# A change to a kernel

A Trainium2 kernel in Tile. Each change is traced through the code before it is run; then its result is given, and at the end why.

## The inputs

The reference program's inputs, by name, type and shape:

~~~text
x: float32 [8, 256, 512]
ctx_2048: float32 [8, 256, 512]
L0_xattn_Wq: float32 [512, 512]
L0_xattn_Wk: float32 [128, 512]
L0_xattn_Wv: float32 [128, 512]
L0_xattn_Wfc: float32 [512, 512]
L0_xattn_bfc: float32 [512]
L0_ffn_gate_weight: float32 [8, 512]
L0_ffn_gate_w: float32 [8, 352, 512]
L0_ffn_up_w: float32 [8, 352, 512]
L0_ffn_down_w: float32 [8, 512, 352]
L0_ffn_sh_gate_w: float32 [704, 512]
L0_ffn_sh_up_w: float32 [704, 512]
L0_ffn_sh_down_w: float32 [512, 704]
~~~

## The kernel

This version passes the check below.

~~~python
from contextlib import ExitStack
import concourse.bass as bass
import concourse.tile as tile
from concourse import mybir
from concourse.masks import make_identity
from concourse._compat import with_exitstack
F32 = mybir.dt.float32
I32 = mybir.dt.int32
ENG = mybir.EngineType
AF = mybir.ActivationFunctionType
ALU = mybir.AluOpType
AX = mybir.AxisListType
P = 128
B, S, D = 8, 256, 512
NT = B * S
NTT = NT // P
NC = D // P
QC = S // P
H, KVH, HD = 32, 8, 16
GH = H // KVH
NG = KVH // 4
KA = HD + 1
N_EXP, F = 8, 352
FS = 704
SCH = [(5, FS - 5 * P)] + [(k, P) for k in range(5)]
FCH = [(0, 128), (128, 128), (256, 96)]
TB = 512
NTB = NT // TB
TOP_K = 2
S_R = NT + P
N_TILE = TOP_K * NT // P - 1 + N_EXP
N_RUN = N_TILE - 2
N_PLAN = N_TILE - N_EXP
W = 528
W_ID = D + N_EXP
EPS = 1e-5
PSUM = bass.MemoryType.PSUM
LAG = 4
UNITS = 8
DEEP = 4
@with_exitstack
def xattn_ffn(
    ctx: ExitStack,
    tc: tile.TileContext,
    x: bass.AP,
    ctxT: bass.AP,
    wq: bass.AP,
    wkv: bass.AP,
    wfc: bass.AP,
    bfc: bass.AP,
    wgate: bass.AP,
    wsg: bass.AP,
    wsd: bass.AP,
    wgu: bass.AP,
    wd: bass.AP,
    out: bass.AP,
):
    nc = tc.nc
    ctx.enter_context(tc.manual_schedule(engines={ENG.PE, ENG.Activation, ENG.DVE, ENG.SP}))
    keep = ctx.enter_context(tc.tile_pool(name="keep", bufs=1))
    dram = ctx.enter_context(tc.tile_pool(name="dram", bufs=1, space=bass.MemoryType.DRAM))
    ps_m = ctx.enter_context(tc.tile_pool(name="ps_m", bufs=3, space=PSUM))
    right = ctx.enter_context(ExitStack())
    left = ctx.enter_context(ExitStack())
    ident = keep.tile([P, P], F32, name="ident")
    make_identity(nc, ident)
    t_exp = keep.tile([P, N_PLAN], I32, name="t_exp")
    t_row = keep.tile([P, N_PLAN], I32, name="t_row")
    t_one = keep.tile([P, N_PLAN, N_EXP], F32, name="t_one")
    t_all = keep.tile([P, 1], I32, name="t_all")
    t_end = keep.tile([P, N_EXP], I32, name="t_end")
    blank = dram.tile([P, W], F32, name="blank")
    rows = dram.tile([N_EXP * S_R + P, W], F32, name="rows")
    feed = Shared(right, tc, ps_m, wsg, wsd, out)
    tail = attention(
        left, tc, ps_m, feed, x, ctxT, wq, wkv, wfc, bfc, wgate, out, ident,
        rows, t_exp, t_row, t_one, t_all, t_end, blank,
    )
    left.close()
    routed(ctx, tc, ps_m, wgu, wd, ident, rows, t_exp, t_row, t_one, t_all, t_end, blank, out, tail, right)
class Shared:
    TOTAL = (11 + 2 * 3) * 1.72
    def __init__(self, ph, tc, ps_m, wsg, wsd, out):
        self.nc, self.ps_m, self.wsg, self.wsd, self.out = tc.nc, ps_m, wsg, wsd, out
        wp = ph.enter_context(tc.tile_pool(name="wsh", bufs=1, side="right"))
        self.sums = ph.enter_context(tc.tile_pool(name="sums", bufs=2, side="right"))
        act = ph.enter_context(tc.tile_pool(name="act", bufs=1, side="right"))
        self.work = ph.enter_context(tc.tile_pool(name="sg", bufs=2, side="right"))
        self.gu = {
            k: wp.tile([P, NC, 2 * n if n == P else P], F32, name=f"gu_w{k}") for k, n in SCH
        }
        self.down = wp.tile([P, len(SCH), D], F32, name="down")
        self.hT, self.acc = {}, {}
        self.act = act.tile([P, len(SCH), S], F32, name="act")
        self.nc.gpsimd.memset(self.act[SCH[0][1] :, SCH[0][0]], 0.0)
    def load(self):
        nc = self.nc
        for k, n in SCH:
            nc.sync.dma_start(self.gu[k], self.wsg[:, :, 2 * P * k : 2 * P * k + 2 * n])
            yield
        nc.sync.dma_start(self.down, self.wsd)
        yield
    def pieces(self, b):
        nc, ps_m = self.nc, self.ps_m
        hT = self.hT.pop(b)
        act = self.act
        for k, n in SCH:
            ps = ps_m.tile([P, 2, S], F32, tag="m", name=f"gu{b}_{k}")
            for i in range(2 if n == P else 1):
                for c in range(NC):
                    nc.tensor.matmul(
                        ps[:, i],
                        lhsT=self.gu[k][:, c, i * P : (i + 1) * P],
                        rhs=hT[:, c],
                        start=(c == 0),
                        stop=(c == NC - 1),
                    )
                if i == 0 and n == P:
                    yield 1.72, True, 0
            gate, up = ps[:n, 0], ps[:, 1] if n == P else ps[n:, 0]
            sg = self.work.tile([P, S], F32, tag="sg", name=f"sg{b}_{k}")
            nc.scalar.activation(sg[:n], gate, AF.Tanh, scale=0.5)
            nc.vector.scalar_tensor_tensor(sg[:n], sg[:n], 1.0, gate, ALU.add, ALU.mult)
            nc.vector.scalar_tensor_tensor(act[:n, k], sg[:n], 0.5, up, ALU.mult, ALU.mult)
            yield 1.72, False, 0
        acc = self.acc.pop(b)
        for q in range(QC):
            ps = ps_m.tile([P, D], F32, tag="m", name=f"o{b}_{q}")
            for i, (k, n) in enumerate(SCH):
                nc.tensor.matmul(
                    ps,
                    lhsT=act[:, k, q * P : (q + 1) * P],
                    rhs=self.down[:, k],
                    start=(i == 0),
                    stop=(i == len(SCH) - 1),
                )
                if i in (1, 3):
                    yield 1.72, True, 0
            nc.vector.tensor_add(acc[q], ps, acc[q])
            t0 = (b * QC + q) * P
            nc.sync.dma_start(self.out[t0 : t0 + P, :], acc[q])
            yield 1.72, False, 0
class Stage:
    def __init__(self, pieces, total, start, due, *after, urgent=False):
        self.pieces, self.total, self.start, self.due = pieces, total, start, due
        self.after, self.urgent = after, urgent
        self.cost, self.over, self.open, self.rest, self.free = 0.0, False, False, 0.0, False
    def step(self):
        piece = next(self.pieces, None)
        if piece is None:
            self.over, self.open, self.free = True, False, False
            return 0.0
        cost, self.open, self.rest, *free = piece
        self.free = bool(free)
        self.cost += cost
        return cost
    def may(self):
        return all(s.over for s in self.after)
    def ready(self):
        return self.rest <= 0 and self.may()
    def ahead(self, now):
        return self.cost / self.total - (now - self.start) / (self.due - self.start)
class Gate:
    over = False
class Others:
    def __init__(self):
        self.stages, self.open, self.cuts = [], [], 0
    def add(self, *stage, **kind):
        s = Stage(*stage, **kind)
        self.stages.append(s)
        return s
    def passed(self, cost, but=None):
        for s in self.stages:
            if s is not but:
                s.rest -= cost
    def step(self, s):
        if self.open and s is not self.open[-1]:
            if s.urgent and not self.open[-1].urgent and self.cuts < 2:
                self.cuts += 1
            else:
                s = self.open[-1]
        cost = s.step()
        self.passed(cost, s)
        if s in self.open:
            self.open.remove(s)
        if s.open:
            self.open.append(s)
        if not self.open:
            self.cuts = 0
        if s.over:
            self.stages.remove(s)
        return cost
    def free(self):
        for s in self.stages[:]:
            while s.free and s.ready():
                s.step()
                if s.over:
                    self.stages.remove(s)
    def fill(self, now, least, most, warm=None):
        done = 0.0
        while done < most:
            self.free()
            some = [s for s in self.stages if s.ready()]
            if some:
                s = min(some, key=lambda s: s.ahead(now))
                if done >= least and s.ahead(now) > 0:
                    break
                done += self.step(s)
            elif warm and done < least:
                warm()
                self.passed(0.44)
                done += 0.44
            else:
                break
        self.free()
    def finish(self, s):
        while not s.over:
            self.free()
            if s.over:
                break
            some = [t for t in self.stages if t.ready()]
            if s.ready():
                self.step(s)
            elif some:
                self.step(min(some, key=lambda t: t.ahead(t.due)))
            else:
                some = [t for t in self.stages if t.may()]
                t = min(some, key=lambda t: t.rest)
                self.passed(t.rest)
                self.step(t)
class Copies:
    def __init__(self, nc):
        self.by = {"ACT": nc.scalar.copy, "DVE": nc.vector.tensor_copy}
        self.free = "ACT"
    def __call__(self, dst, src):
        self.by[self.free](dst, src)
def alone(tc, dma):
    tc.declare_no_dep(dma, group="rows", reason="no two of them write the same row")
    tc.add_to_no_dep_group("rows", dma)
def routed(ctx, tc, ps_m, wgu, wd, ident, rows, t_exp, t_row, t_one, t_all, t_end, blank, out, tail, right):
    nc = tc.nc
    weights = ctx.enter_context(tc.tile_pool(name="weights", bufs=1, reuse_waits="tile"))
    early = ctx.enter_context(tc.tile_pool(name="early", bufs=2, reuse_waits="tile"))
    ps_g = ctx.enter_context(tc.tile_pool(name="ps_g", bufs=2, space=PSUM, reuse_waits="tile"))
    ps_y = ctx.enter_context(tc.tile_pool(name="ps_y", bufs=1, space=PSUM, reuse_waits="tile"))
    wgu_all = weights.tile([P, N_EXP, NC, 2 * F], F32, name="wgu_all")
    wd_all = weights.tile([P, N_EXP, len(FCH), D], F32, name="wd_all")
    because = "worked out on the chip, at most N_EXP - 1 and N_EXP * S_R"
    def value(table, i, engine, top):
        return nc.values_load(
            table[0:1, i : i + 1],
            engines=(engine,),
            min_val=0,
            max_val=top,
            skip_runtime_bounds_check_because=because,
        )
    def up_weights(e):
        nc.sync.dma_start(wgu_all[:, e], wgu[e])
    def down_weights(e):
        nc.sync.dma_start(wd_all[:, e], wd[e])
    xs, xTs, acts, aTs, exps, w1s, ids = {}, {}, {}, {}, {}, {}, {}
    def load(i):
        first = i * S_R if i < N_EXP else value(t_row, i - N_EXP, ENG.SP, N_EXP * S_R)
        xs[i] = early.tile([P, W], F32, tag="xs", bufs=3, name=f"xs{i}")
        nc.sync.dma_start(xs[i], rows[bass.ds(first, P), :])
    def turn(i):
        row = xs.pop(i)
        ps = ps_m.tile([P, NC, P], F32, tag="m", name=f"rx{i}")
        for c in range(NC):
            nc.tensor.transpose(ps[:, c], row[:, c * P : (c + 1) * P], ident)
        xTs[i] = early.tile([P, NC, P], F32, tag="xT", name=f"rxT{i}")
        nc.scalar.copy(xTs[i], ps)
        w1s[i] = early.tile([P, 1], F32, tag="w1", bufs=5, name=f"rw1_{i}")
        if i < N_EXP:
            nc.vector.tensor_copy(w1s[i], row[:, D + i : D + i + 1])
        else:
            wt = early.tile([P, N_EXP], F32, tag="wt", name=f"rw{i}")
            nc.vector.tensor_mul(wt, row[:, D : D + N_EXP], t_one[:, i - N_EXP])
            nc.vector.tensor_reduce(w1s[i], wt, AX.X, ALU.add)
        ids[i] = early.tile([P, 1], I32, tag="id", bufs=6, name=f"rid{i}")
        nc.vector.tensor_copy(ids[i], row[:, W_ID : W_ID + 1].bitcast(I32))
    def up(i):
        e = exps[i] = i if i < N_EXP else value(t_exp, i - N_EXP, ENG.PE, N_EXP - 1)
        gu = [ps_g.tile([P, F], F32, tag=f"g{k}", name=f"rg{i}_{k}") for k in range(2)]
        xT = xTs.pop(i)
        for k in range(2):
            for c in range(NC):
                w = wgu_all[:, bass.ds(e, 1), c, k * F : (k + 1) * F]
                nc.tensor.matmul(
                    gu[k],
                    lhsT=xT[:, c],
                    rhs=w.rearrange("p o f -> p (o f)"),
                    start=(c == 0),
                    stop=(c == NC - 1),
                )
        sg = work.tile([P, F], F32, tag="sg", name=f"rsg{i}")
        nc.scalar.activation(sg, gu[0], AF.Silu)
        acts[i] = work.tile([P, F], F32, tag="act", name=f"ract{i}")
        nc.vector.tensor_mul(acts[i], gu[1], sg)
    def turn_act(i):
        a = acts.pop(i)
        ps = ps_m.tile([P, len(FCH), P], F32, tag="m", name=f"ra{i}")
        for fc, (f0, fn) in enumerate(FCH):
            nc.tensor.transpose(ps[:fn, fc], a[:, f0 : f0 + fn], ident)
        aT = aTs[i] = work.tile([P, len(FCH), P], F32, tag="aT", name=f"raT{i}")
        nc.vector.tensor_copy(aT[:, :2], ps[:, :2])
        nc.vector.tensor_copy(aT[: FCH[2][1], 2], ps[: FCH[2][1], 2])
    def down(i):
        e = exps.pop(i)
        o = ps_y.tile([P, D], F32, tag="y", name=f"ro{i}")
        aT = aTs.pop(i)
        for fc, (_, fn) in enumerate(FCH):
            w = wd_all[:fn, bass.ds(e, 1), fc]
            nc.tensor.matmul(
                o,
                lhsT=aT[:fn, fc],
                rhs=w.rearrange("p o d -> p (o d)"),
                start=(fc == 0),
                stop=(fc == len(FCH) - 1),
            )
        y = work.tile([P, D], F32, tag="y", bufs=3, name=f"ry{i}")
        nc.vector.tensor_scalar(y, o, w1s.pop(i), None, ALU.mult)
        nc.gpsimd.indirect_dma_start(
            out=out,
            out_offset=bass.IndirectOffsetOnAxis(ap=ids.pop(i), axis=0),
            in_=y,
            in_offset=None,
            compute_op=ALU.add,
        )
    up_weights(0)
    down_weights(0)
    for i in range(3):
        load(i)
    for e in (1, 2):
        up_weights(e)
        down_weights(e)
    for e in range(N_EXP):
        to = value(t_end, e, ENG.SP, N_EXP * S_R)
        alone(tc, nc.sync.dma_start(rows[bass.ds(to, P), :], blank).ins)
    while tail.cost < 0.8 * tail.total:
        tail.step()
    turn(0)
    while not tail.over:
        tail.step()
    right.close()
    work = ctx.enter_context(
        tc.tile_pool(name="rwork", bufs=2, side="right", reuse_waits="tile")
    )
    def run(tiles):
        a, n = tiles[0], tiles[-1] + 1
        for i in range(a, n + 1):
            if a + 3 <= i + 2 < n:
                load(i + 2)
            if i + 3 < N_EXP:
                up_weights(i + 3)
                down_weights(i + 3)
            if i + 1 < n:
                turn(i + 1)
            if i < n:
                up(i)
            if a < i:
                down(i - 1)
            if i < n:
                turn_act(i)
    run(range(N_RUN))
    filled = nc.values_load(
        t_all[0:1, 0:1],
        min_val=0,
        max_val=N_PLAN,
        skip_runtime_bounds_check_because=because,
    )
    with tc.If(filled > N_RUN - N_EXP):
        for i in range(N_RUN, min(N_RUN + 3, N_TILE)):
            load(i)
        turn(N_RUN)
        run(range(N_RUN, N_TILE))
def attention(
    ph, tc, ps_m, feed, x, ctxT, wq, wkv, wfc, bfc, wgate, out, ident,
    rows, t_exp, t_row, t_one, t_all, t_end, blank,
):
    nc = tc.nc
    cp = ph.enter_context(tc.tile_pool(name="aconst", bufs=1))
    p1 = ph.enter_context(tc.tile_pool(name="p1", bufs=1))
    p2 = ph.enter_context(tc.tile_pool(name="p2", bufs=2))
    p3 = ph.enter_context(tc.tile_pool(name="p3", bufs=DEEP))
    small = ph.enter_context(tc.tile_pool(name="small", bufs=2))
    late = ph.enter_context(tc.tile_pool(name="late", bufs=1))
    ps_s = ph.enter_context(tc.tile_pool(name="ps_s", bufs=1, space=PSUM))
    ps_av = ph.enter_context(tc.tile_pool(name="ps_av", bufs=1, space=PSUM))
    nc.scalar.preload_act_table_set("exp_and_others")
    before = late.tile([P, P], F32, name="before")
    ones = late.tile([P, P], F32, name="ones")
    nc.gpsimd.memset(ones, 1.0)
    nc.gpsimd.affine_select(
        out=before,
        in_=ones,
        compare_op=ALU.is_gt,
        fill=0.0,
        base=0,
        pattern=[[1, P]],
        channel_multiplier=-1,
    )
    numbers = late.tile([P, N_EXP + NTT], I32, name="numbers")
    nc.gpsimd.iota(numbers[:, :N_EXP], pattern=[[S_R, N_EXP]], base=0, channel_multiplier=0)
    nc.gpsimd.iota(numbers[:, N_EXP:], pattern=[[P, NTT]], base=0, channel_multiplier=1)
    first = late.tile([P, N_EXP], F32, name="first")
    nc.vector.tensor_copy(first, numbers[:, :N_EXP])
    count = late.tile([P, N_EXP], F32, name="count")
    nc.gpsimd.memset(count, 0.0)
    empty = late.tile([P, W], F32, name="empty")
    nc.gpsimd.memset(empty, 0.0)
    nc.gpsimd.iota(
        empty[:, W_ID : W_ID + 1].bitcast(I32), pattern=[[0, 1]], base=NT, channel_multiplier=1
    )
    mhalf = late.tile([P, QC], F32, name="mhalf")
    nc.gpsimd.memset(mhalf, -0.5)
    lower = late.tile([P, N_EXP, N_EXP], F32, name="lower")
    nc.gpsimd.memset(lower, 1.0)
    nc.gpsimd.affine_select(
        out=lower,
        in_=lower,
        compare_op=ALU.is_gt,
        fill=0.0,
        base=0,
        pattern=[[1, N_EXP], [-1, N_EXP]],
        channel_multiplier=0,
    )
    nms = {}
    vs = [cp.tile([P, QC, KVH, 32], F32, name=f"v{i}") for i in range(DEEP)]
    for i, t in enumerate(vs):
        (nc.gpsimd if i else nc.vector).memset(t, 1.0)
    kTs = [cp.tile([P, NG, S], F32, name=f"kT{i}") for i in range(DEEP)]
    for i, t in enumerate(kTs):
        (nc.gpsimd if i else nc.vector).memset(t, 1.0)
    def load_tiles(pool, b, key, bufs):
        tiles = []
        for q in range(QC):
            t = pool.tile([P, D], F32, tag=f"{key}{q}", bufs=bufs, name=f"{key}{b}_{q}")
            nc.sync.dma_start(t, x[(b * QC + q) * P : (b * QC + q + 1) * P, :])
            tiles.append(t)
        return tiles
    def load_batch(b):
        xt = load_tiles(p2, b, "x", 2)
        cT = p2.tile([P, NC, S], F32, tag="cT", name=f"cT{b}")
        nc.sync.dma_start(cT, ctxT[b])
        return xt, cT
    loaded = {0: load_batch(0)}
    wkv_sb = cp.tile([P, NC, 2 * KVH * HD], F32, name="wkv_sb")
    nc.scalar.dma_start(wkv_sb, wkv)
    wq_sb = cp.tile([P, NC, D], F32, name="wq_sb")
    nc.sync.dma_start(wq_sb, wq)
    loaded[1] = load_batch(1)
    bfc_sb = cp.tile([P, D], F32, name="bfc_sb")
    wg_sb = cp.tile([P, NC, 32], F32, name="wg_sb")
    nc.gpsimd.memset(wg_sb, 0.0)
    chunks = cp.tile([P, N_EXP], F32, name="chunks")
    nc.gpsimd.memset(chunks, 0.0)
    for c in range(NC):
        nc.gpsimd.affine_select(
            out=chunks,
            in_=chunks,
            compare_op=ALU.not_equal,
            fill=1.0,
            base=-32 * c,
            pattern=[[-1, N_EXP]],
            channel_multiplier=1,
        )
    wfc_sb = cp.tile([P, NC, D], F32, name="wfc_sb")
    def moments(mv, tile_, q, key):
        st = small.tile([P, 6], F32, tag="st", name=f"st{key}_{q}")
        nc.vector.bn_stats(st, tile_)
        nc.vector.bn_aggr(mv[:, q], st)
    def deviation(mv, b, key):
        rstd = small.tile([P, QC], F32, tag=f"rstd{key}", name=f"rstd{key}{b}")
        nc.vector.tensor_scalar(rstd, mv[:, :, 1], EPS, None, ALU.add)
        nc.gpsimd.tensor_tensor(rstd, rstd, mhalf, ALU.pow)
        return rstd
    def centred(dst, src, mv, rstd, q):
        nc.vector.tensor_scalar(
            dst, src, mv[:, q, 0:1], rstd[:, q : q + 1], ALU.subtract, ALU.mult
        )
    def transposed(row, dst, name):
        ps = ps_m.tile([P, NC, P], F32, tag="m", name=name)
        for c in range(NC):
            nc.tensor.transpose(ps[:, c], row[:, c * P : (c + 1) * P], ident)
        copy(dst, ps)
    copy = Copies(nc)
    qTs, os_, to_route = {}, {}, {}
    def project(b):
        xt, cT = loaded.pop(b)
        mv = small.tile([P, QC, 2], F32, tag="mva", name=f"mva{b}")
        for q in range(QC):
            moments(mv, xt[q], q, f"a{b}")
        rstd = deviation(mv, b, "a")
        yield 0, False, 2.0, True
        for q in range(QC):
            centred(xt[q], xt[q], mv, rstd, q)
        yield 0, False, 0
        v, kT = vs[b % DEEP], kTs[b % DEEP]
        ps = ps_m.tile([P, 2 * S], F32, tag="m", name=f"pkv{b}")
        for c in range(NC):
            nc.tensor.matmul(
                ps[:, :S],
                lhsT=wkv_sb[:, c, : KVH * HD],
                rhs=cT[:, c],
                start=(c == 0),
                stop=(c == NC - 1),
            )
        yield 1.72, True, 0
        for kc in range(QC):
            for c in range(NC):
                nc.tensor.matmul(
                    ps[:, S + kc * P : S + (kc + 1) * P],
                    lhsT=cT[:, c, kc * P : (kc + 1) * P],
                    rhs=wkv_sb[:, c, KVH * HD :],
                    start=(c == 0),
                    stop=(c == NC - 1),
                )
        k = p1.tile([P, S], F32, tag="k", name=f"k{b}")
        copy(k, ps[:, :S])
        copy(
            v[:, :, :, :HD], ps[:, S:].rearrange("p (q g d) -> p q g d", q=QC, d=HD)
        )
        for g in range(KVH):
            G, r = divmod(g, 4)
            dma = nc.scalar if b == 0 and G else nc.sync
            dma.dma_start(kT[32 * r : 32 * r + HD, G], k[g * HD : (g + 1) * HD])
        yield 1.72, False, 0
        xT = p1.tile([P, NC, S], F32, tag="xT", name=f"xT{b}")
        for q in range(QC):
            transposed(xt[q], xT[:, :, q * P : (q + 1) * P], f"tx{b}_{q}")
            yield 0.44, False, 0.8
        if b + 2 < B:
            loaded[b + 2] = load_batch(b + 2)
        qT = qTs[b] = p3.tile([P, NG, GH, S], F32, tag="qT", name=f"qT{b}")
        q = p1.tile([P, NG, 2, S], F32, tag="q", name=f"q{b}")
        for G in range(NG):
            ps = ps_m.tile([P, 2, S], F32, tag="m", name=f"pq{b}_{G}")
            for i in range(2):
                part = slice((2 * G + i) * P, (2 * G + i + 1) * P)
                for c in range(NC):
                    nc.tensor.matmul(
                        ps[:, i],
                        lhsT=wq_sb[:, c, part],
                        rhs=xT[:, c],
                        start=(c == 0),
                        stop=(c == NC - 1),
                    )
                if i == 0:
                    yield 1.72, True, 0
            copy(q[:, G], ps)
            done = slice(G, G + 1) if b == 0 else slice(0, NG if G == NG - 1 else 0)
            for i in range(2):
                for r in range(4):
                    if done.stop:
                        (nc.scalar if b == 0 and i else nc.sync).dma_start(
                            qT[32 * r : 32 * r + HD, done, i::2],
                            q[(4 * i + r) * HD : (4 * i + r + 1) * HD, done],
                        )
            yield 1.72, False, 0
    def unit(k):
        b, k = divmod(k, UNITS)
        G, k = divmod(k, UNITS // NG)
        return b, G, k // QC * 2, k % QC
    def maxima(k):
        b, G, j0, qc = unit(k)
        qT, kT = qTs[b], kTs[b % DEEP]
        ps = ps_s.tile([P, 4, 2, S], F32, tag="s", name=f"s1_{b}_{G}_{qc}_{j0}")
        for j in range(2):
            for r in range(4):
                band = slice(32 * r, 32 * r + HD)
                nc.tensor.matmul(
                    ps[:, r, j],
                    lhsT=qT[band, G, j0 + j, qc * P : (qc + 1) * P],
                    rhs=kT[band, G],
                    start=True,
                    stop=True,
                )
        if qc == 0:
            nms[b, G, j0] = small.tile([P, QC, 4, 2], F32, tag="nm", bufs=3, name=f"nm{b}_{G}_{j0}")
        nc.vector.tensor_reduce(nms[b, G, j0][:, qc], ps, AX.X, ALU.max, negate=True)
    def place(k):
        b, G, j0, _ = unit(k)
        nm = nms.pop((b, G, j0))
        ps = ps_m.tile([P, S], F32, tag="m", name=f"tn{b}_{G}_{j0}")
        for qc in range(QC):
            nc.tensor.transpose(
                ps[: 2 * 4, qc * P : (qc + 1) * P], nm[:, qc].rearrange("p r j -> p (r j)"), ident
            )
        row = small.tile([2 * 4, S], F32, tag="nmT", bufs=1, name=f"nmT{b}_{G}_{j0}")
        nc.scalar.copy(row, ps[: 2 * 4])
        under = qTs[b].rearrange("(r x) g j s -> r x g j s", x=32)[:, HD, G, j0 : j0 + 2]
        nc.scalar.dma_start(under, row)
    def weights(k):
        b, G, j0, kc = unit(k)
        if k % UNITS == 0:
            os_[b] = p2.tile([P, NC, S], F32, tag="o", name=f"o{b}")
        qT, kT = qTs[b], kTs[b % DEEP]
        ps = ps_s.tile([P, 4, 2, S], F32, tag="s", name=f"s2_{b}_{G}_{kc}_{j0}")
        for r in range(4):
            band = slice(32 * r, 32 * r + KA)
            nc.tensor.matmul(
                ps[:, r],
                lhsT=kT[band, G, kc * P : (kc + 1) * P],
                rhs=qT[band, G, j0 : j0 + 2],
                start=True,
                stop=True,
            )
        ex = p2.tile([P, 4, 2, S], F32, tag="ex", name=f"ex{b}_{G}_{kc}_{j0}")
        nc.scalar.activation(ex, ps, AF.Exp, scale=HD**-0.5)
        return ex
    avs = {}
    def values(k, ex):
        b, G, j0, kc = unit(k)
        if kc == 0:
            avs[k] = ps_av.tile([P, 2, S], F32, tag="av", name=f"av{b}_{G}_{j0}")
        av = avs[k - kc]
        for r in range(4):
            nc.tensor.matmul(
                av[32 * r : 32 * r + 32],
                lhsT=vs[b % DEEP][:, kc, 4 * G + r],
                rhs=ex[:, r],
                start=(kc == 0),
                stop=(kc == QC - 1),
            )
        if kc == QC - 1:
            divide(b, G, j0, avs.pop(k - kc))
    def divide(b, G, j0, av):
        turned = p2.tile([P, 2, S // 32, 32], F32, tag="avt", name=f"avt{b}_{G}_{j0}")
        nc.vector.transpose(
            turned.rearrange("p j a m -> p (j a m)"), av.rearrange("p j s -> p (j s)")
        )
        rec = small.tile([P, 2, S // 32, 1], F32, tag="rec", name=f"rec{b}_{G}_{j0}")
        nc.vector.reciprocal(rec, turned[:, :, :, HD : HD + 1])
        both = p2.tile([P, S // 32, 2, HD], F32, tag="both", name=f"both{b}_{G}_{j0}")
        nc.vector.tensor_mul(
            both.rearrange("p a j d -> p j a d"),
            turned[:, :, :, :HD],
            rec.to_broadcast([P, 2, S // 32, HD]),
        )
        nc.vector.transpose(
            os_[b][:, G * 2 + j0 // 2], both.rearrange("p a j d -> p (a j d)")
        )
    def close(b):
        acc = feed.acc[b] = load_tiles(feed.sums, b, "acc", 2)
        for q in range(QC):
            nc.gpsimd.tensor_add(acc[q], acc[q], bfc_sb)
        o = os_.pop(b)
        yield 0, False, 2.4
        mv = small.tile([P, QC, 2], F32, tag="mvf", name=f"mvf{b}")
        for qc in range(QC):
            ps = ps_m.tile([P, D], F32, tag="m", name=f"fc{b}_{qc}")
            for c in range(NC):
                nc.tensor.matmul(
                    ps,
                    lhsT=o[:, c, qc * P : (qc + 1) * P],
                    rhs=wfc_sb[:, c],
                    start=(c == 0),
                    stop=(c == NC - 1),
                )
                if c == 1:
                    yield 1.72, True, 0
            nc.vector.tensor_add(acc[qc], ps, acc[qc])
            moments(mv, acc[qc], qc, f"f{b}")
            if qc == 0:
                yield 1.72, False, 0
        rstd = deviation(mv, b, "f")
        yield 1.72, False, 2.6, True
        n_rows = []
        for qc in range(QC):
            n = small.tile([P, W], F32, tag="row", bufs=4, name=f"lnf{b}_{qc}")
            centred(n[:, :D], acc[qc], mv, rstd, qc)
            n_rows.append(n)
        yield 0, False, 1.6
        hT = feed.hT[b] = feed.sums.tile([P, NC, S], F32, tag="hT", name=f"hT{b}")
        for qc, n in enumerate(n_rows):
            transposed(n, hT[:, :, qc * P : (qc + 1) * P], f"th{b}_{qc}")
            yield 0.44, False, 1.0
        to_route[b] = hT, n_rows
    def ranks(s, n, name):
        shape = [P, QC, n, n]
        mine, other = s.unsqueeze(3).to_broadcast(shape), s.unsqueeze(2).to_broadcast(shape)
        gt = small.tile(shape, F32, tag=f"gt{n}", bufs=1, name=f"gt{name}")
        nc.vector.tensor_tensor(gt, other, mine, ALU.is_gt)
        eq = small.tile(shape, F32, tag=f"eq{n}", bufs=1, name=f"eq{name}")
        nc.vector.tensor_tensor(eq, other, mine, ALU.is_equal)
        nc.vector.tensor_mul(eq, eq, lower[:, :n, :n].unsqueeze(1).to_broadcast(shape))
        nc.vector.tensor_add(gt, gt, eq)
        rank = small.tile([P, QC, n], F32, tag=f"rank{n}", bufs=2, name=f"rank{name}")
        nc.vector.tensor_reduce(rank, gt, AX.X, ALU.add)
        return rank
    def router(b, rest):
        hT, n_rows = to_route.pop(b)
        ps = ps_m.tile([P, S], F32, tag="m", name=f"lc{b}")
        for c in range(NC):
            nc.tensor.matmul(
                ps[32 * c : 32 * c + 32], lhsT=wg_sb[:, c], rhs=hT[:, c], start=True, stop=True
            )
        parts = small.tile([P, S], F32, tag="parts", bufs=1, name=f"parts{b}")
        copy(parts, ps)
        yield 0.6, False, 1.2
        ps = ps_m.tile([P, QC, N_EXP], F32, tag="m", name=f"lg{b}")
        for qc in range(QC):
            nc.tensor.matmul(
                ps[:, qc],
                lhsT=parts[:, qc * P : (qc + 1) * P],
                rhs=chunks,
                start=True,
                stop=True,
            )
        shape = [P, QC, N_EXP]
        top = small.tile([P, QC, 1], F32, tag="top", name=f"top{b}")
        nc.vector.tensor_reduce(top, ps, AX.X, ALU.max)
        s = small.tile(shape, F32, tag="score", name=f"score{b}")
        nc.vector.tensor_tensor(s, ps, top.to_broadcast(shape), ALU.subtract)
        nc.scalar.activation(s, s, AF.Exp)
        yield 0.45, False, 1.5 + rest, True
        total = small.tile([P, QC, 1], F32, tag="total", name=f"total{b}")
        nc.vector.tensor_reduce(total, s, AX.X, ALU.add)
        nc.vector.reciprocal(total, total)
        nc.vector.tensor_mul(s, s, total.to_broadcast(shape))
        pairs = s.rearrange("p q (g e) -> p q g e", e=2)
        best = small.tile([P, QC, 4], F32, tag="best", name=f"best{b}")
        nc.vector.tensor_reduce(best, pairs, AX.X, ALU.max)
        yield 0, False, rest, True
        gr = ranks(best, 4, f"g{b}")
        yield 0, False, rest, True
        gm = small.tile([P, QC, 4], F32, tag="gm", name=f"gm{b}")
        nc.vector.tensor_scalar(gm, gr, 2.0, None, ALU.is_lt)
        nc.vector.tensor_mul(pairs, pairs, gm.unsqueeze(3).to_broadcast([P, QC, 4, 2]))
        yield 0, False, rest, True
        er = ranks(s, N_EXP, f"e{b}")
        sel = small.tile(shape, F32, tag="sel", name=f"sel{b}")
        nc.vector.tensor_scalar(sel, er, float(TOP_K), None, ALU.is_lt)
        nc.vector.tensor_mul(s, s, sel)
        yield 0, False, 3.0
        pos = ps_m.tile([P, 2, QC, N_EXP], F32, tag="m", name=f"pos{b}")
        flat = sel.rearrange("p q e -> p (q e)")
        for k, m in enumerate((before, ones)):
            nc.tensor.matmul(
                pos[:, k].rearrange("p q e -> p (q e)"), lhsT=m, rhs=flat, start=True, stop=True
            )
        place = small.tile(shape, F32, tag="place", name=f"place{b}")
        for qc in range(QC):
            nc.vector.tensor_add(place[:, qc], count, first)
            nc.vector.tensor_add(place[:, qc], place[:, qc], pos[:, 0, qc])
            nc.vector.tensor_add(count, count, pos[:, 1, qc])
        yield 0.9, False, rest, True
        for qc in range(QC):
            tt = b * QC + qc
            nc.vector.tensor_copy(n_rows[qc][:, D : D + N_EXP], s[:, qc])
            nc.gpsimd.tensor_copy(
                n_rows[qc][:, W_ID : W_ID + 1].bitcast(I32),
                numbers[:, N_EXP + tt : N_EXP + tt + 1],
            )
            nc.gpsimd.memset(n_rows[qc][:, W_ID + 1 :], 0.0)
        for k in range(TOP_K):
            mine = small.tile(shape, F32, tag="mine", name=f"mine{b}_{k}")
            nc.vector.scalar_tensor_tensor(mine, er, float(k), place, ALU.is_equal, ALU.mult)
            at = small.tile([P, QC, 1], F32, tag="at", name=f"at{b}_{k}")
            nc.vector.tensor_reduce(at, mine, AX.X, ALU.add)
            idx = small.tile([P, QC, 1], I32, tag="idx", bufs=4, name=f"idx{b}_{k}")
            nc.vector.tensor_copy(idx, at)
            for qc in range(QC):
                send(n_rows[qc], idx[:, qc])
            yield 0, False, rest, True
    def send(row, idx):
        dma = nc.gpsimd.indirect_dma_start(
            out=rows,
            out_offset=bass.IndirectOffsetOnAxis(ap=idx, axis=0),
            in_=row,
            in_offset=None,
        ).ins
        alone(tc, dma)
    def plan():
        behind = late.tile([P, N_EXP], F32, name="behind")
        nc.vector.tensor_add(behind, count, first)
        nc.vector.tensor_copy(t_end, behind)
        n16 = late.tile([P, NTT], F32, name="n16")
        nc.vector.tensor_copy(n16, numbers[:, N_EXP:])
        nc.vector.tensor_scalar(n16, n16, n16[:, 0:1], float(P), ALU.subtract, ALU.add)
        yield 0, False, 0, True
        shape = [P, N_EXP, NTT]
        more = late.tile(shape, F32, name="more")
        nc.vector.tensor_tensor(
            more,
            count.unsqueeze(2).to_broadcast(shape),
            n16.unsqueeze(1).to_broadcast(shape),
            ALU.is_gt,
        )
        tiles = late.tile([P, N_EXP], F32, name="tiles")
        nc.vector.tensor_reduce(tiles, more, AX.X, ALU.add)
        shape = [P, N_EXP, N_EXP]
        upto = late.tile(shape, F32, name="upto")
        nc.vector.tensor_mul(upto, lower, tiles.unsqueeze(1).to_broadcast(shape))
        start = late.tile([P, N_EXP], F32, name="start")
        nc.vector.tensor_reduce(start, upto, AX.X, ALU.add)
        end = late.tile([P, N_EXP], F32, name="end")
        nc.vector.tensor_add(end, start, tiles)
        yield 0, False, 0, True
        nt_i = late.tile([P, N_PLAN], I32, name="nt_i")
        nc.gpsimd.iota(nt_i, pattern=[[1, N_PLAN]], base=0, channel_multiplier=0)
        n_t = late.tile([P, N_PLAN], F32, name="n_t")
        nc.vector.tensor_copy(n_t, nt_i)
        shape = [P, N_PLAN, N_EXP]
        mine = n_t.unsqueeze(2).to_broadcast(shape)
        here = small.tile([P, W], F32, tag="row", bufs=4, name="here")
        here = here[:, : N_PLAN * N_EXP].rearrange("p (t e) -> p t e", e=N_EXP)
        nc.vector.tensor_tensor(here, mine, end.unsqueeze(1).to_broadcast(shape), ALU.is_ge)
        e_t = late.tile([P, N_PLAN], F32, name="e_t")
        nc.vector.tensor_reduce(e_t, here, AX.X, ALU.add)
        nc.vector.tensor_tensor(t_one, mine, start.unsqueeze(1).to_broadcast(shape), ALU.is_ge)
        nc.vector.tensor_sub(t_one, t_one, here)
        yield 0, False, 0, True
        base = late.tile([P, N_EXP], F32, name="base")
        nc.vector.scalar_tensor_tensor(base, start, float(-P), first, ALU.mult, ALU.add)
        nc.vector.tensor_mul(here, t_one, base.unsqueeze(1).to_broadcast(shape))
        row = late.tile([P, N_PLAN], F32, name="row")
        nc.vector.tensor_reduce(row, here, AX.X, ALU.add)
        nc.vector.scalar_tensor_tensor(row, n_t, float(P), row, ALU.mult, ALU.add)
        nc.vector.tensor_scalar(row, row, float(P), None, ALU.add)
        no = late.tile([P, N_PLAN], F32, name="no")
        nc.vector.tensor_scalar(no, e_t, N_EXP - 0.5, None, ALU.is_gt)
        rest = late.tile([P, N_PLAN], F32, name="rest")
        nc.vector.tensor_scalar(rest, row, -1.0, float(N_EXP * S_R), ALU.mult, ALU.add)
        nc.vector.tensor_mul(rest, rest, no)
        nc.vector.tensor_add(row, row, rest)
        nc.vector.tensor_copy(t_row, row)
        nc.vector.tensor_sub(e_t, e_t, no)
        nc.vector.tensor_copy(t_exp, e_t)
        nc.vector.tensor_copy(t_all, end[:, N_EXP - 1 :])
        yield 0, False, 0.0
    PROJECT = 6 * 1.72 + 2 * 0.44
    CLOSE = 2 * (0.44 + 2 * 1.72)
    ROUTER = 0.6 + 0.45 + 0.9
    def warm():
        ps = ps_m.tile([P, NC, P], F32, tag="m", name="warm")
        for c in range(2):
            nc.tensor.matmul(ps[:, c], lhsT=ident, rhs=ident, start=True, stop=True)
    n = B * UNITS
    order = [("max", k) for k in range(LAG)]
    for k in range(UNITS):
        order += [("max", k + LAG)] if k + LAG < UNITS else []
        order.append(("exp", k))
    order += [("max", k + UNITS) for k in range(LAG)]
    for k in range(UNITS, n):
        order += [("max", k + LAG)] if k + LAG < n else []
        order.append(("exp", k))
    others = Others()
    for _ in range(8):
        warm()
    projected = [others.add(project(0), PROJECT, 0, 1)]
    others.finish(projected[0])
    gates = {}
    for b in range(1, B):
        start = -LAG if b < DEEP else UNITS * b - 5.5 * LAG
        projected.append(
            others.add(project(b), PROJECT, start, UNITS * b - 1.5 * LAG, projected[-1])
        )
        if b >= DEEP:
            gates[b] = Gate()
            projected[b].after += (gates[b],)
    shared, routers, ex, now = [], [], {}, -LAG
    to_place, to_sum = [], []
    def beside():
        for k in to_sum if len(to_sum) == QC else ():
            values(k, ex.pop(k))
            others.passed(1.0)
            b, k = divmod(k, UNITS)
            if k == UNITS - 1:
                closed(b)
            if k % QC == QC - 1:
                to_sum.clear()
        for k in to_place:
            place(k)
            others.passed(0.22)
        to_place.clear()
    def closed(b):
        end = UNITS * (b + 1)
        if b + DEEP in gates:
            gates[b + DEEP].over = True
        cl = others.add(close(b), CLOSE, end, end + 4.5, *shared[-2:-1], urgent=b == B - 1)
        routers.append(
            others.add(
                router(b, 1.0 if b < B - 2 else 0.0),
                ROUTER,
                end + 4,
                end + 11,
                cl,
                *routers[-1:],
                urgent=b == B - 1,
            )
        )
        shared.append(
            others.add(feed.pieces(b), feed.TOTAL, end + 6, end + 16.5, cl, *shared[-1:])
        )
    def transfers():
        nc.sync.dma_start(wfc_sb, wfc)
        yield
        nc.sync.dma_start(bfc_sb, bfc.partition_broadcast(P))
        nc.sync.dma_start(wg_sb[:, :, :N_EXP], wgate)
        yield
        yield from feed.load()
        nc.sync.dma_start(out[NT:, :], empty[:, :D])
        nc.sync.dma_start(rows[N_EXP * S_R :, :], empty)
        nc.sync.dma_start(blank, empty)
        yield
        nc.sync.dma_start(
            rows[: N_EXP * S_R].rearrange("(e s) w -> s e w", s=S_R)[:P],
            empty.unsqueeze(1).to_broadcast([P, N_EXP, W]),
        )
    loads = transfers()
    others.fill(-LAG, 2.0, 2.0, warm)
    for i, (what, k) in enumerate(order):
        dull = warm if i < 44 else None
        if what == "max":
            if k % UNITS == 0:
                others.finish(projected[k // UNITS])
            copy.free = "ACT"
            maxima(k)
            others.passed(1.0)
            gap = 2.9
            work = 1.0 * (len(to_sum) == QC) * QC
            beside()
            if k % QC == QC - 1:
                to_place.append(k)
            most = 4.6
        else:
            copy.free = "DVE"
            now = k
            ex[k] = weights(k)
            others.passed(1.1)
            gap = 2.2
            work = 1.0 * (len(to_sum) == QC) * QC + 0.44 * len(to_place)
            beside()
            to_sum.append(k)
            most = 4.3 if k + LAG < n else 6.0
        others.fill(now, gap - work, most - work, dull)
        if i >= 2:
            next(loads, None)
    copy.free = "ACT"
    beside()
    others.finish(routers[-1].after[0])
    others.finish(routers[-1])
    others.finish(others.add(plan(), 1.0, 0, 1))
    for s in shared[:-1]:
        others.finish(s)
    return shared[-1]
def kernel(**inputs):
    import numpy as np
    import concourse.bacc as bacc
    from concourse.bass_utils import run_bass_kernel_spmd
    a = {k: np.asarray(v) for k, v in inputs.items()}
    def chunked(w):
        return w.T.reshape(NC, P, -1).transpose(1, 0, 2)
    def up(w):
        return w.reshape(-1, F, D).transpose(0, 2, 1).reshape(-1, NC, P, F).transpose(0, 2, 1, 3)
    def down(w):
        t = np.zeros((w.shape[0], len(FCH) * P, D), w.dtype)
        t[:, :F] = w
        return t.reshape(-1, len(FCH), P, D).transpose(0, 2, 1, 3)
    def shared_up(gate, up):
        parts = []
        for k, n in sorted(SCH):
            parts += [chunked(w[k * P : k * P + n]) for w in (gate, up)]
        return np.concatenate(parts, axis=2)
    def shared_down(w):
        t = np.zeros((len(SCH) * P, D), w.dtype)
        t[:FS] = w.T
        return t.reshape(len(SCH), P, D).transpose(1, 0, 2)
    arrays = {
        "x": a["x"].reshape(NT, D),
        "ctxT": a["ctx_2048"].transpose(0, 2, 1).reshape(B, NC, P, S).transpose(0, 2, 1, 3),
        "wq": chunked(a["L0_xattn_Wq"])
        .reshape(P, NC, NG, 4, 2, 2, HD)
        .transpose(0, 1, 2, 4, 5, 3, 6)
        .reshape(P, NC, D),
        "wkv": np.concatenate([chunked(a["L0_xattn_Wk"]), chunked(a["L0_xattn_Wv"])], axis=2),
        "wfc": np.ascontiguousarray(a["L0_xattn_Wfc"].T)
        .reshape(NG, 4, 2, 2, HD, D)
        .transpose(1, 3, 4, 0, 2, 5)
        .reshape(P, NC, D),
        "bfc": a["L0_xattn_bfc"],
        "wgate": chunked(a["L0_ffn_gate_weight"]),
        "wsg": shared_up(a["L0_ffn_sh_gate_w"], a["L0_ffn_sh_up_w"]),
        "wsd": shared_down(a["L0_ffn_sh_down_w"]),
        "wgu": np.concatenate([up(a["L0_ffn_gate_w"]), up(a["L0_ffn_up_w"])], axis=3),
        "wd": down(a["L0_ffn_down_w"].transpose(0, 2, 1)),
    }
    arrays = {k: np.ascontiguousarray(v) for k, v in arrays.items()}
    nc = bacc.Bacc("TRN2", target_bir_lowering=False, num_devices=1)
    args = [nc.dram_tensor(k, v.shape, F32, kind="ExternalInput").ap() for k, v in arrays.items()]
    args.append(nc.dram_tensor("y", (NT + P, D), F32, kind="ExternalOutput").ap())
    with tile.TileContext(nc) as tc:
        xattn_ffn(tc, *args)
    r = run_bass_kernel_spmd(nc, [arrays], core_ids=[0])
    return r.results[0]["y"][:NT].reshape(B, S, D)
~~~

## The check

Each version is built for the chip and then run in the instruction-level simulator with its race detector on. The run must end, and the outputs must be finite and agree with the reference within bounds. A version can fail by a data race, a semaphore race, a deadlock, NaN or inf, wrong values, a read of memory that it has not written, or a refusal by the build. The simulator fills memory that was never written with NaN and refuses most reads of bytes that still belong to an earlier tile. Tile gives a tile its slot at its first write; tiles of one tag take their slots in the order in which the code first writes them, while other ready work may be reordered; a deadlock over slots is found when the kernel is built.

## Change 1, to the kernel above

~~~diff
--- before.py
+++ after.py
@@ -37,7 +37,7 @@
 PSUM = bass.MemoryType.PSUM
 LAG = 4
 UNITS = 8
-DEEP = 4
+DEEP = 5
 @with_exitstack
 def xattn_ffn(
     ctx: ExitStack,
@@ -407,7 +407,7 @@
     nc.vector.tensor_copy(first, numbers[:, :N_EXP])
     count = late.tile([P, N_EXP], F32, name="count")
     nc.gpsimd.memset(count, 0.0)
-    empty = late.tile([P, W], F32, name="empty")
+    empty = small.tile([P, W], F32, tag="row", bufs=4, name="empty")
     nc.gpsimd.memset(empty, 0.0)
     nc.gpsimd.iota(
         empty[:, W_ID : W_ID + 1].bitcast(I32), pattern=[[0, 1]], base=NT, channel_multiplier=1
@@ -435,12 +435,15 @@
     def load_tiles(pool, b, key, bufs):
         tiles = []
         for q in range(QC):
-            t = pool.tile([P, D], F32, tag=f"{key}{q}", bufs=bufs, name=f"{key}{b}_{q}")
+            if pool:
+                t = pool.tile([P, D], F32, tag=f"{key}{q}", bufs=bufs, name=f"{key}{b}_{q}")
+            else:
+                t = feed.down[:, q]
             nc.sync.dma_start(t, x[(b * QC + q) * P : (b * QC + q + 1) * P, :])
             tiles.append(t)
         return tiles
     def load_batch(b):
-        xt = load_tiles(p2, b, "x", 2)
+        xt = load_tiles(None if b == 1 else p2, b, "x", 1)
         cT = p2.tile([P, NC, S], F32, tag="cT", name=f"cT{b}")
         nc.sync.dma_start(cT, ctxT[b])
         return xt, cT
@@ -521,15 +524,20 @@
         copy(
             v[:, :, :, :HD], ps[:, S:].rearrange("p (q g d) -> p q g d", q=QC, d=HD)
         )
-        for g in range(KVH):
-            G, r = divmod(g, 4)
-            dma = nc.scalar if b == 0 and G else nc.sync
-            dma.dma_start(kT[32 * r : 32 * r + HD, G], k[g * HD : (g + 1) * HD])
+        def put(G, dma):
+            for r in range(4):
+                g = 4 * G + r
+                dma.dma_start(kT[32 * r : 32 * r + HD, G], k[g * HD : (g + 1) * HD])
+        put(0, nc.sync)
+        if b > 0:
+            put(1, nc.sync)
         yield 1.72, False, 0
         xT = p1.tile([P, NC, S], F32, tag="xT", name=f"xT{b}")
         for q in range(QC):
             transposed(xt[q], xT[:, :, q * P : (q + 1) * P], f"tx{b}_{q}")
             yield 0.44, False, 0.8
+        if b == 0:
+            put(1, nc.scalar)
         if b + 2 < B:
             loaded[b + 2] = load_batch(b + 2)
         qT = qTs[b] = p3.tile([P, NG, GH, S], F32, tag="qT", name=f"qT{b}")
@@ -626,13 +634,13 @@
         if kc == QC - 1:
             divide(b, G, j0, avs.pop(k - kc))
     def divide(b, G, j0, av):
-        turned = p2.tile([P, 2, S // 32, 32], F32, tag="avt", name=f"avt{b}_{G}_{j0}")
+        turned = p2.tile([P, 2, S // 32, 32], F32, tag="avt", bufs=1, name=f"avt{b}_{G}_{j0}")
         nc.vector.transpose(
             turned.rearrange("p j a m -> p (j a m)"), av.rearrange("p j s -> p (j s)")
         )
         rec = small.tile([P, 2, S // 32, 1], F32, tag="rec", name=f"rec{b}_{G}_{j0}")
         nc.vector.reciprocal(rec, turned[:, :, :, HD : HD + 1])
-        both = p2.tile([P, S // 32, 2, HD], F32, tag="both", name=f"both{b}_{G}_{j0}")
+        both = p2.tile([P, S // 32, 2, HD], F32, tag="both", bufs=1, name=f"both{b}_{G}_{j0}")
         nc.vector.tensor_mul(
             both.rearrange("p a j d -> p j a d"),
             turned[:, :, :, :HD],
@@ -745,7 +753,7 @@
             nc.vector.tensor_add(place[:, qc], count, first)
             nc.vector.tensor_add(place[:, qc], place[:, qc], pos[:, 0, qc])
             nc.vector.tensor_add(count, count, pos[:, 1, qc])
-        yield 0.9, False, rest, True
+        yield 0.45, False, rest, True
         for qc in range(QC):
             tt = b * QC + qc
             nc.vector.tensor_copy(n_rows[qc][:, D : D + N_EXP], s[:, qc])
@@ -832,7 +840,7 @@
         yield 0, False, 0.0
     PROJECT = 6 * 1.72 + 2 * 0.44
     CLOSE = 2 * (0.44 + 2 * 1.72)
-    ROUTER = 0.6 + 0.45 + 0.9
+    ROUTER = 0.6 + 0.45 + 0.45
     def warm():
         ps = ps_m.tile([P, NC, P], F32, tag="m", name="warm")
         for c in range(2):
@@ -919,7 +927,7 @@
             copy.free = "ACT"
             maxima(k)
             others.passed(1.0)
-            gap = 2.9
+            gap = 3.2 if len(to_sum) == QC else 2.6
             work = 1.0 * (len(to_sum) == QC) * QC
             beside()
             if k % QC == QC - 1:
~~~

### Trace

1. Hunks in order.
- `DEEP = 5`: `p3` gets five `qT` slots, `vs` and `kTs` five tiles each; `gates` begin at b=5.
- `empty` moves from `late` to `small`, tag `row`, 4 slots.
- `load_tiles`: without a pool it uses `feed.down[:, q]`. Batch 1 goes there; every other batch uses tags `x0`, `x1` with `bufs=1`.
- `put`: for b=0 the G=1 kT transfers come after the transposes.
- `avt`, `both`: one slot each.
- Router yield 0.9 to 0.45, with `ROUTER` to match; `gap` in the max steps becomes 3.2 or 2.6.

2. Space, bytes per partition. `keep` 1824. Right side: gu 22528, down 12288, acc 8192, hT 8192, act 6144, sg 2048 = 59392. `cp`: 20480 + 4096 + 8192 + 2048 + 512 + 32 + 8192 = 43552. `p1` 9216. `p2`: x 4096, cT 8192, o 8192, ex 16384, avt 2048, both 1024 = 39936. `p3` 40960. `small` about 13568, of which `row` is 8448. `late` about 3232. The sum is 211680 against about 208 KiB. It fits by about 1.2 KB.

3. Is `empty` still alive when its slot is wanted? It takes the first `row` slot, then lnf0_0, lnf0_1 and lnf1_0; lnf1_1 needs one of these four released. The readers are in `transfers`. Calls start at i=2: wfc, bfc/wg, six gu, down (i=10), out/rows/blank (i=11), the broadcast (i=12). `close(1)` is added only after exp 15. The last reader comes first, so this closes.

4. Is x1 in `feed.down` consumed before `nc.sync.dma_start(self.down, self.wsd)` at i=10? The opening `fill(-LAG, 2.0, 2.0, warm)` runs project(1)'s moments, five warms, then `centred`. At i=0 two 1.72 pieces cover k and v. At i=1 both transposes go out. The weight load is traced later and gets its WAR edge. Closed.

5. Moved kT transfers for b=0: `k` is still k0, since `put` closes over that generator's local and k1 is written only in project(1). G=1 rows are first read at unit 4. Closed. `avt` and `both` are written and read on DVE in program order, so a single slot only serialises. Closed.

6. Now the x slot. `loaded[b + 2] = load_batch(b + 2)` runs inside project(b), after that batch's transposes. Formerly x(b+2) reused x(b)'s slot. With `bufs=1`, x3 is loaded in project(1) but needs x2 released, and x2's readers are in project(2), still unwritten. In general the load of x(b+2) on SP waits for the `centred` and transposes of project(b+1). `manual_schedule` names SP, PE, DVE and Activation, so each keeps program order. Question: does anything before project(b+1)'s readers need an SP transfer placed behind that load?

7. First trips.
- x3 is issued at i=2. project(2) starts at i=4; its transposes fall at i=5 and i=6. The score matmuls on PE in between use only qT0 and kT0, and project(2)'s k and v matmuls use cT2, loaded ahead of x3; k2's copy waits for k1's transfers of i=0, ahead of x3. No cycle.
- x4 is issued at i=6. project(3) starts at i=9 and transposes at i=10. q2's copies wait for q1's transfers (i=3), ahead of x4. No cycle.
- x5 is issued at i=11. project(4) still has start -4, since 4 < DEEP. It starts at i=13, does k and v at i=14 and its transposes at i=15. `maxima(8)` comes at i=16. No cycle.

8. Middle trip: x6, in project(4). At i=16 (max 8, `now` = 7) `beside()` sums units 6 and 7 and calls `closed(0)`, which opens gate 5 and adds `close(0)` with start 8, due 12.5. The fill is (7, 1.2, 2.6). project(4) stands at 4.32/11.2 - 11/30 = 0.02, `close(0)` at +0.22. project(4) steps and issues x6 on SP. x6 needs x5's slot; x5's readers are in project(5), which has start 18, due 34, and must follow `projected[4]`.

9. i=17 (max 9), fill(7, 2.6, 4.6): project(4) is open and steps 1.72. It is now at 7.76/11.2 - 0.37 = 0.33, so `close(0)` at 0.22 is least. It runs `load_tiles(feed.sums, b, "acc", 2)`: acc0 is issued on SP behind x6. Its rest is 2.4; one more project(4) piece brings it to 0.68.

10. i=18: the max passes 1.0 and `close(0)` is ready. The open project(4) piece ends, then `close(0)` issues half of fc0. i=19: the other half, followed by `nc.vector.tensor_add(acc[qc], ps, acc[qc])` on DVE. project(5) would stand at 0 - (7 - 18)/16 = 0.69, above close's 0.44, and has not begun. Its `bn_stats`, `centred` and transposes therefore lie later on DVE and PE.

11. The cycle: DVE's add waits for acc0's load; that load is behind x6 on the in-order SP program; x6 waits for x5's release; x5's release needs project(5)'s `bn_stats` and `centred`, behind the add on DVE. `manual_schedule` names DVE, so the add cannot be overtaken. More cT slots do not help: x6 itself is stuck.

12. Could the estimate of pace be off by a piece? project(5) would have to put both transposes before the first acc add of `close(0)`. Its gate opens only in the same `closed(0)` call that adds `close(0)`, project(4) has four PE pieces left, and close's due is 12.5 against 34. The margin is wide.

13. Router costs alter only pacing; data edges stay tracked. No new operand is of an illegal kind.

14. Weighing: space, `empty` and the loan of `feed.down` hold. The single x slot with loads two batches ahead survives the reuses by x2, x3, x4 and x5 and closes a wait cycle at x6 against acc0. Tile finds slot deadlocks at build, so the forecast is a deadlock reported there.

Verdict before the run: it deadlocks (chance of passing: 8 in 100).

### Result

The version deadlocked.

~~~text
DeadlockException: Deadlock detected!
Tile x6_0_962 (needed by I-963, InstDMACopy from kernel.py::442) is waiting for a slot of tag 'x0' of pool 'p2' (bufs=1); all of that tag's slots are held by x5_0_771.
Tile s2_1_0_0_0_1097 (needed by I-1098, InstMatmult from kernel.py::610) is waiting for a slot of tag 's' of pool 'ps_s' (bufs=1); all of that tag's slots are held by s1_1_1_0_0_1054.
If the tiles on a line above must be live at the same time, raise bufs= for their tag or give some of them another tag.
  line 1002, in kernel: with tile.TileContext(nc) as tc:
~~~

## Trying a fix

Steps 8 to 11 found this fault: `x6_0` waits for the one `x0` slot, held by `x5_0`, whose readers lie later. The `s2_1_0_0_0` line follows: `s1_1_1_0_0`'s reduction sits behind the DVE work that step 11 shows stuck. Each load must follow its slot's last reader.

~~~diff
--- before.py
+++ after.py
@@ -539,6 +539,7 @@
         if b == 0:
             put(1, nc.scalar)
-        if b + 2 < B:
-            loaded[b + 2] = load_batch(b + 2)
+        following = b + 1 if b else 2
+        if b != 1 and following < B:
+            loaded[following] = load_batch(following)
         qT = qTs[b] = p3.tile([P, NG, GH, S], F32, tag="qT", name=f"qT{b}")
         q = p1.tile([P, NG, 2, S], F32, tag="q", name=f"q{b}")
~~~

Project(0) now loads x2, project(1) loads nothing, and each later project(b) loads x(b+1) after its own transposes, the last readers of the single slot. Batch 1 stays in `feed.down`. The two cT slots suffice, and `projected[-1]` keeps the next project behind the load. Space and the pacing of pieces do not change, so the total of 211680 stands. The remaining risk is a fault after x6 that the first deadlock hid; that looks small. Chance of passing: 88 in 100.

The patched version passed the check.

The pass shows that the new load order builds without a deadlock and that the first one hid no other fault that this check reports; the patched version was not run on a chip. The patch cures the fault: from batch 3 on, each load comes after the single slot's last readers. It gives up loading x and `cT` two batches ahead there. Since `cT` still has two slots, moving only the x load would keep its lead; that form was not run. The try's sentence that each load must follow its slot's last reader is stricter than needed: in change 1 the loads of x3, x4 and x5 came before those readers, and step 7 finds no cycle there. It is enough that those readers need nothing queued behind the load on SP.

## Why change 1 failed

The deciding rule comes from the code and the message: a load on an in-order engine must not need a slot whose release depends on work behind it on that engine. Before the change each x tag had two slots, so a load two batches ahead took the slot of the batch that the same `project(b)` had just transposed.

On a chip. The build stops while the instructions are being ordered, so no program exists and nothing reaches a chip.

The trace in hindsight. The trace's forecast of a deadlock was right. Steps 8 to 11 decided it: x6 at i=16, acc0 behind it at i=17, the add at i=19. Recounted, 4.32/11.2 - 11/30 is 0.02, the fill bounds are 1.2 and 2.6, `close(0)` stands at 0.22, and `project(5)` at 0.69. Step 2's 211680 adds up with its approximate `small` and `late`. The patched version leaves the pools unchanged and passes, which settles the doubts about space, the loan of `feed.down` and the early `empty`. The message confirms x6 against x5; it does not name acc0, so that link rests on the code's order.

To carry over. When a pool tag loses a buffer while its loads stay the same distance ahead, find for each reuse who releases the old tile, and check that nothing queued on the loading engine behind the new load is needed before that release.
